# A change to a kernel

A Trainium2 kernel in raw Bass. Each change is traced through the code before it is run; then its result is given, and at the end why.

## The inputs

From the reference program:

~~~python
kernel_name = 'mk_metaformer_d2_conv_nchw128_0a6681'
~~~

The reference program's inputs, by name, type and shape:

~~~text
x: float32 [2, 128, 64, 64]
L0_conv_b1_offw: float32 [2, 128, 1, 1]
L0_conv_b1_offb: float32 [2]
L0_conv_b1_modw: float32 [1, 128, 1, 1]
L0_conv_b1_modb: float32 [1]
L0_conv_b1_regw: float32 [256, 128, 1, 1]
L0_conv_b1_gng: float32 [256]
L0_conv_b1_gnb: float32 [256]
L0_conv_b2_offw: float32 [2, 128, 1, 1]
L0_conv_b2_offb: float32 [2]
L0_conv_b2_modw: float32 [1, 128, 1, 1]
L0_conv_b2_modb: float32 [1]
L0_conv_b2_regw: float32 [256, 128, 1, 1]
L0_conv_b2_gng: float32 [256]
L0_conv_b2_gnb: float32 [256]
L0_conv_b3_offw: float32 [18, 128, 3, 3]
L0_conv_b3_offb: float32 [18]
L0_conv_b3_modw: float32 [9, 128, 3, 3]
L0_conv_b3_modb: float32 [9]
L0_conv_b3_regw: float32 [256, 128, 3, 3]
L0_conv_b3_gng: float32 [256]
L0_conv_b3_gnb: float32 [256]
L0_conv_b4_offw: float32 [98, 128, 7, 7]
L0_conv_b4_offb: float32 [98]
L0_conv_b4_modw: float32 [49, 128, 7, 7]
L0_conv_b4_modb: float32 [49]
L0_conv_b4_regw: float32 [256, 128, 7, 7]
L0_conv_b4_gng: float32 [256]
L0_conv_b4_gnb: float32 [256]
L0_conv_pool_w: float32 [256, 128, 1, 1]
L0_conv_pool_gng: float32 [256]
L0_conv_pool_gnb: float32 [256]
L0_conv_fuse_w: float32 [128, 1280, 1, 1]
L0_conv_fuse_gng: float32 [128]
L0_conv_fuse_gnb: float32 [128]
L0_ffn_router_w: float32 [128, 8]
L0_ffn_router_b: float32 [8]
L0_ffn_expert_w: float32 [8, 128, 128]
L0_ffn_expert_b: float32 [8, 128]
L1_conv_in_proj_w: float32 [512, 128]
L1_conv_dwconv_w: float32 [512, 1, 5, 5]
L1_conv_conv1d_w: float32 [256, 1, 4]
L1_conv_conv1d_b: float32 [256]
L1_conv_x_proj_w: float32 [40, 256]
L1_conv_dt_proj_w: float32 [256, 8]
L1_conv_dt_proj_b: float32 [256]
L1_conv_A_log: float32 [256, 16]
L1_conv_D: float32 [256]
L1_conv_out_proj_w: float32 [128, 256]
L1_conv_ca_fc1_w: float32 [16, 256]
L1_conv_ca_fc2_w: float32 [256, 16]
L1_conv_sa_conv_w: float32 [1, 2, 7]
L1_ffn_gate_w: float32 [64, 128]
L1_ffn_gate_b: float32 [64]
L1_ffn_weight1: float32 [64, 129, 512]
L1_ffn_weight2: float32 [64, 513, 128]
~~~

## The kernel

This version passes the check below. Parts that the changes do not touch are left out, as marked.

~~~python
from contextlib import ExitStack
import numpy as np
import concourse.bass as bass
from concourse import mybir
ALU = mybir.AluOpType
ACT = mybir.ActivationFunctionType
F32 = mybir.dt.float32
I32 = mybir.dt.int32
AX_X = mybir.AxisListType.X
P = 128
B = 2
H = W = 64
L = H * W
N = B * L
TILE = 128
TILES = N // TILE
TPG = 4
GROUPS = TILES // TPG
GPB = GROUPS // B
SPAN = TPG * TILE
O = 256
HALVES = O // P
# ... lines 23 to 34 left out
    def __init__(self, eng, sem, base=0):
        self.eng, self.sem, self.base, self.n = eng, sem, base, 0
# ... lines 37 to 49 left out
    def sb(name, shape, dt=F32):
        return ctx.enter_context(nc.sbuf_tensor(f"{tag}_{name}", shape, dt))
    def pb(name, shape, dt=F32):
        return ctx.enter_context(nc.psum_tensor(f"{tag}_{name}", shape, dt))
    def sem(name):
        held.append(nc.alloc_semaphore(f"{tag}_{name}"))
        return held[-1]
# ... lines 57 to 59 left out
        _, _, sem = tools(nc, ctx, "id")
# ... lines 61 to 70 left out
def table_writer(sp, tables, t):
# ... lines 72 to 84 left out
    def image(b, part, index):
        count = TILES // B // TABLE_PARTS
        r, v, h = index // 4, index // 2 % 2, index % 2
        src = t.tok[b][r * W:(r + 1) * W, part * count:(part + 1) * count, :]
        first = 1 + r - v + 2 * count * part
        dst = quads[b][first:first + 2 * count - 1:2, 1 - h:1 - h + W, v, h]
# ... lines 91 to 100 left out
def convolve(nc, pe, t, c, half, part, parts):
    work = [None, *CONV_TAPS]
    share = -(-len(work) // parts)
    for tap in work[part * share:(part + 1) * share]:
        if tap is None:
            pe.wait_ge(t.patched, KMAX * (2 * c + half) + 1)
            if c > 0 or half > 0:
                pe.wait_ge(t.sorted_out, (c * TPG + 2 * half) * SORTS)
            for second in range(2):
                nc.tensor.matmul(t.conv_ps[:, second, 0:COLS], t.ones[:], t.bias[:], start=second == 0,
                                 stop=False, skip_group_check=second > 0)
            continue
        ky, kx = tap
        middle = tap == (HALO, HALO)
        inner = 2 <= ky <= 4 and 2 <= kx <= 4
        if c == 0 and half == 0 and (ky, kx) == (0, OW_SPLIT):
            pe.wait_ge(t.loaded4[1], 16 * KMAX)
            pe.wait_ge(t.loaded, 16 * OFFSET_LOADS)
        n = COLS if middle else C1 if inner else C3
        if ky == 0:
            pe.wait_ge(t.patched, KMAX * (2 * c + half) + kx + 1)
        for second in (1, 0):
            closes = middle and second == 0
            row = ky + 2 * second
            m = nc.tensor.matmul(t.conv_ps[:, second, 0:n], t.patch[:, kx, row * W:(row + 2) * W],
                                 t.ow[:, ky, kx, 0:n], start=False, stop=closes, skip_group_check=not closes)
            if middle:
                m.then_inc(t.convolved, 1)
# ... lines 129 to 132 left out
def sort(nc, act, t, c, half):
# ... lines 134 to 137 left out
    for j in (2 * half, 2 * half + 1):
        src, dst = t.conv_ps[:, j % 2], t.raw[:, j]
# ... lines 140 to 149 left out
def image_norm(nc, ident, d, tables, t, fu):
    x_dram, eps = d["x"], 1e-6
    RING = 8
    PARTS = 7
    CONV_FROM = (1, 1 + PARTS)
    SHIFTS = {CONV_FROM[half] + i: (half, range(2 * i, min(2 * i + 2, KMAX))) for half in range(2) for i in range(4)}
    with ExitStack() as ctx:
        sb, pb, sem = tools(nc, ctx, "ln0")
# ... lines 158 to 167 left out
        cleared = sem("cleared")
# ... lines 169 to 296 left out
COLS_GN = SLOTS_IN * HALVES
# ... lines 298 to 301 left out
        sb, _, sem = tools(nc, ctx, "fu")
# ... lines 303 to 317 left out
def deformable(nc, d, ident, tables, t, fu, xp_dram, y_dram, stats_sb, mean_sb):
# ... lines 319 to 338 left out
    VT = TPG // 2
# ... lines 340 to 342 left out
    with ExitStack() as ctx:
        sb, pb, sem = tools(nc, ctx, "df")
        base_sb, row_sb, raw, conv_ps = t.base, t.row, t.raw, t.conv_ps
# ... lines 346 to 368 left out
        scale = sb("scale", [P, COLS_GN])
# ... lines 370 to 380 left out
        cleared = sem("cleared")
# ... lines 382 to 418 left out
        def group_loop(eng, unit, after=lambda g, ring, tap: None):
# ... lines 420 to 525 left out
        def _(dve):
# ... lines 527 to 625 left out
            def weights(c, ring):
                own = Tally(dve, steps, c * PER + PER_POSITION + PER_INDEX + PER_FACTOR)
                v = nc.vector
                for k, (m, f) in enumerate(((m_lo, pos), (m_lo, frac), (m_hi, pos), (m_hi, frac))):
                    dst = weight_sb[:, bass.ds(ring, 1), :, :, k].rearrange("p o k j -> p (o j) k")
# ... lines 631 to 828 left out
        def _(act):
# ... lines 830 to 841 left out
            def weigh(g, use, tap, slot):
                act.wait_ge(dealt, g * TAPS + tap + 1)
                act.wait_ge(gathered[slot], (use + 1) * (16 * TPG))
                for v in range(4):
                    if v == 2:
                        act.wait_ge(summed, g * TAPS + tap + SLOTS)
                    for j in range(VT, TPG):
                        src = corners[slot][:, j, v, :]
                        dst = src if v < 2 else part_ps[:, j, v - 2, :]
                        nc.scalar.activation(dst, src, ACT.Copy,
                                             scale=share[slot][:, j - VT, v:v + 1]).then_inc(weighed_a, 1)
# ... lines 853 to 883 left out
            def hidden(at):
# ... lines 885 to 888 left out
                elif at == 10:
                    act.wait_ge(spread, 4)
                    for h in range(HALVES):
                        c = TERMS + h
                        nc.scalar.activation(pooled[:, h:h + 1], mvs[:, c, 0:1], ACT.Relu, bias=shift[:, c:c + 1],
                                             scale=scale[:, c:c + 1]).then_inc(rooted, 1)
# ... lines 895 to 897 left out
                elif k is not None and k < TERMS // 2:
# ... lines 899 to 901 left out
                    for i in (2 * k, 2 * k + 1):
                        nc.scalar.activation(fu.terms[i], fu.terms[i], ACT.Relu, bias=shift[:, i:i + 1],
                                             scale=scale[:, i:i + 1]).then_inc(term_active, 1)
                elif k == TERMS // 2 + 2:
                    act.wait_ge(terms_summed, (f + 1) * (TERMS // 2))
                    nc.scalar.activation(fu.norm0[:, f * SPAN:(f + 1) * SPAN], aside_ps[:], ACT.Identity,
                                         bias=pooled_part[:]).then_inc(fused_done, 1)
# ... lines 909 to 933 left out
        sb, pb, sem = tools(nc, ctx, tag)
# ... lines 935 to 981 left out
def mix_tokens(nc, d, ident, fu, images, norm, x_dram, out_dram):
    E = EXPERTS
    RING = 6
    GROUPS = len(images) * GPB
    with ExitStack() as ctx:
        sb, pb, sem = tools(nc, ctx, "mx")
# ... lines 988 to 1026 left out
        cleared = sem("cleared")
        placed = sem("placed")
        x_loaded = [sem(f"x_loaded{r}") for r in range(RING)]
        active = sem("active")
# ... lines 1031 to 1201 left out
        def _(act):
            act.wait_ge(cleared, 3)
            def activate(g):
                f = held(g)
                nc.scalar.activation(f, f, ACT.Relu, bias=fu.shift_f[image(g)][:],
                                     scale=fu.scale_f[image(g)][:]).then_inc(active, 1)
            def keep_xn(g):
# ... lines 1209 to 1211 left out
                nc.scalar.activation(xn[g % 2][:], chan_ps[:], ACT.Copy).then_inc(xn_kept, 1)
            def keep_gate(g):
# ... lines 1214 to 1216 left out
                nc.scalar.activation(gate_t[:], small_ps[0:TPG * E, P:2 * P], ACT.Copy).then_inc(gate_kept, 1)
            def keep_norm(g):
                act.wait_ge(back2, g + 1)
                nc.scalar.activation(held(g), chan_ps[:], ACT.Copy).then_inc(norm_kept, 1)
# ... lines 1221 to 1223 left out
            def root1(g):
                act.wait_ge(moments1, g + 1)
                nc.scalar.activation(std1[:], mv1[:, :, 1], ACT.Sqrt, bias=eps1[:]).then_inc(rooted1, 1)
            def root2(g):
                act.wait_ge(moments2, g + 1)
                nc.scalar.activation(std2[:], mv2[:, :, 1], ACT.Sqrt, bias=eps2[:]).then_inc(rooted2, 1)
# ... lines 1230 to 1248 left out
        def _(dve):
            v = nc.vector
            own = Tally(dve, steps)
            v.memset(expert_b[:], 0.0).then_inc(cleared, 1)
            v.memset(eps1[:], 1e-5).then_inc(cleared, 1)
            v.memset(eps2[:], 1e-6).then_inc(cleared, 1)
# ... lines 1255 to 1306 left out
            def shift(g):
                dve.wait_ge(routed, g + 1)
                own.done(v.tensor_tensor(logit[:], small_ps[:, 0:TPG * E].rearrange("p (j e) -> p j e", e=E),
                                         router_b[:].unsqueeze(1).broadcast_to([P, TPG, E]), ALU.add))
# ... lines 1311 to 1316 left out
            def rank(g):
                dve.wait_ge(exped, g + 1)
                own.done(v.tensor_reduce(total[:], ez[:], AX_X, ALU.add))
# ... lines 1320 to 1329 left out
                own.done(v.tensor_reduce(peak[:], top[:, :, 0:2], AX_X, ALU.add))
# ... lines 1331 to 1334 left out
            def choose_two(g):
# ... lines 1336 to 1348 left out
                v.tensor_tensor(mine[:], mine[:], pick[:], ALU.add).then_inc(gated, 1)
            def finish(g):
                dve.wait_ge(accumulated, TPG * (g + 1))
                v.tensor_tensor(x[g % RING][:], x[g % RING][:], out_ps[:], ALU.add).then_inc(mixed, 1)
# ... lines 1353 to 1377 left out
def fuse(nc, fu, y_dram, stats_sb, mean_sb, fused):
    b = B - 1
    SETS = 4
    with ExitStack() as ctx:
        sb, pb, sem = tools(nc, ctx, "fb")
# ... lines 1383 to 1385 left out
        scale = sb("scale", [P, COLS_GN])
# ... lines 1387 to 1418 left out
        group_moments(nc, "gm", fu.average, mean, var, fu.gamma, fu.beta, scale, shift, COLS_GN, EPS_GN)
        with ExitStack() as c2:
# ... lines 1421 to 1425 left out
            part = sem2("part")
            part_kept = sem2("part_kept")
            loaded = [sem2(f"loaded{s}") for s in range(SETS)]
            active = sem2("active")
# ... lines 1430 to 1442 left out
            def _(act):
                def keep(g):
                    act.wait_ge(multiplied, g + 1)
                    nc.scalar.activation(fused[:, g * SPAN:(g + 1) * SPAN], fuse_ps[g % 2][:], ACT.Identity,
                                         bias=pooled_part[:]).then_inc(fused_done, 1)
                for h in range(HALVES):
                    c = TERMS + h
                    nc.scalar.activation(pooled[:, h:h + 1], mean[:, c:c + 1], ACT.Relu, bias=shift[:, c:c + 1],
                                         scale=scale[:, c:c + 1]).then_inc(pool_ready, 1)
                act.wait_ge(part, 1)
                nc.scalar.activation(pooled_part[:], part_ps[:, 0:1], ACT.Copy).then_inc(part_kept, 1)
                act.wait_ge(part_kept, 1)
                for g in range(GPB):
                    act.wait_ge(loaded[g % SETS], (g // SETS + 1) * (16 * TERMS))
                    for t in range(TERMS):
                        nc.scalar.activation(y_in[g % SETS][t][:], y_in[g % SETS][t][:], ACT.Relu, bias=shift[:, t:t + 1],
                                             scale=scale[:, t:t + 1]).then_inc(active, 1)
# ... lines 1460 to 1463 left out
            def _(pe):
# ... lines 1465 to 1468 left out
                m.then_inc(part, 1)
                for g in range(GPB):
                    if g >= 2:
                        pe.wait_ge(fused_done, g - 1)
                    for t in range(TERMS):
                        pe.wait_ge(active, g * TERMS + t + 1)
# ... lines 1475 to 1490 left out
class SampleTiles:
    def __init__(self, nc, ctx):
        sb, pb, sem = tools(nc, ctx, "st")
        self.corners = sb("corners", [P, SLOTS, TPG, 4, P])
        self.ow = sb("ow", [P, KMAX, KMAX, COLS])
        self.bias = sb("bias", [1, COLS])
# ... lines 1497 to 1502 left out
        self.conv_ps = pb("conv_ps", [P, 2, 256])
# ... lines 1504 to 1530 left out
CONV1 = 4
SPATIAL = 7
PE_TAPS = 8
POOL_TAPS = 7
def project_and_filter(nc, d, ident, norm, u_dram, total_sb, peak_sb, ztotal_sb, zpeak_sb):
# ... lines 1536 to 1542 left out
    RING = 8
# ... lines 1544 to 1548 left out
    with ExitStack() as ctx:
        sb, pb, sem = tools(nc, ctx, "dw")
        in_w = sb("in_w", [P, ZX * P])
        dw_w = sb("dw_w", [P, ZX, DWK * DWK])
        diag = [sb(f"diag{s}", [P, PE_TAPS, P]) for s in range(2)]
        padded = [sb(f"padded{s}", [P, DWP, DWP]) for s in range(2)]
        aside = [sb(f"aside{s}", [P, SPAN]) for s in range(4)]
        scaled = [sb(f"scaled{s}", [P, SPAN]) for s in range(RING)]
# ... lines 1557 to 1559 left out
        conv_ps = [pb(f"conv_ps{s}", [P, SPAN]) for s in range(4)]
        turn_ps = [pb(f"turn_ps{s}", [P, TPG, P]) for s in range(2)]
        loaded = sem("loaded")
        cleared = sem("cleared")
        projected = sem("projected")
        placed = sem("placed")
        diagonals = sem("diagonals")
        conv_done = sem("conv_done")
        scaled_done = sem("scaled_done")
        consumed = sem("consumed")
        joined = sem("joined")
        filtered = sem("filtered")
# ... lines 1572 to 1588 left out
        def _(sp):
            sp.dma_start(in_w[:], d["in_w"]).then_inc(loaded, 16)
            sp.dma_start(dw_w[:], d["dw_w"]).then_inc(loaded, 16)
            for m in range(CHUNKS):
                blk, b, c = item(m)
                sp.wait_ge(filtered, m + 1)
# ... lines 1595 to 1598 left out
        def _(pool):
            for s in range(2):
                nc.gpsimd.memset(padded[s][:], 0.0).then_inc(cleared, 1)
            for m in range(CHUNKS):
# ... lines 1603 to 1605 left out
                for k in range(1, POOL_TAPS):
                    i = m * POOL_TAPS + k
                    pool.wait_ge(scaled_done, i + 1)
                    if k == 1:
                        nc.gpsimd.tensor_tensor(into, scaled[(i - 1) % RING][:], scaled[i % RING][:],
                                                ALU.add).then_inc(consumed, 2)
                    else:
                        pool.wait_ge(consumed, i)
                        nc.gpsimd.tensor_tensor(into, into, scaled[i % RING][:], ALU.add).then_inc(consumed, 1)
        @block.tensor
        def _(pe):
            pe.wait_ge(loaded, 32)
            pe.wait_ge(cleared, 2)
# ... lines 1619 to 1625 left out
            def convolve(m):
                blk = item(m)[0]
                pe.wait_ge(placed, needs_rows(m))
                pe.wait_ge(diagonals, (blk + 1) * PE_TAPS)
                if m >= 4:
                    pe.wait_ge(filtered, m - 3)
                for k, tap in enumerate(pe_taps):
                    ins = nc.tensor.matmul(conv_ps[m % 4][:], diag[blk % 2][:, k, :], rows_at(m, *tap),
                                           start=(k == 0), stop=(k == PE_TAPS - 1))
                ins.then_inc(conv_done, 1)
            def turn(m):
# ... lines 1637 to 1639 left out
                pe.wait_ge(filtered, m + 1)
# ... lines 1641 to 1643 left out
                for j in range(TPG):
                    ins = nc.tensor.transpose(turn_ps[m % 2][:, j, :], u[m % 4][:, j * TILE:(j + 1) * TILE], ident[:])
                ins.then_inc(turned, 1)
            for m in range(AHEAD):
                project(m)
            for m in range(CHUNKS):
                convolve(m)
# ... lines 1651 to 1657 left out
        def _(act):
            act.wait_ge(loaded, 32)
            act.wait_ge(cleared, 2)
            def diagonal(blk):
                if blk >= 2:
                    act.wait_ge(conv_done, (blk - 1) * GROUPS)
                for k, (ky, kx) in enumerate(pe_taps):
                    t = ky * DWK + kx
                    nc.scalar.activation(diag[blk % 2][:, k, :], ident[:], ACT.Copy,
                                         scale=dw_w[:, blk, t:t + 1]).then_inc(diagonals, 1)
            def place(m):
                c = m % GPB
                act.wait_ge(projected, m + 1)
                if m > 14:
                    act.wait_ge(filtered, m - 14)
                nc.scalar.activation(padded[m // GPB % 2][:, DWH + c * ROWS:DWH + (c + 1) * ROWS, DWH:DWH + W],
                                     image(proj_ps[m % 2]), ACT.Copy).then_inc(placed, 1)
            def scale(m):
                act.wait_ge(placed, needs_rows(m))
                for k, tap in enumerate(pool_taps):
# ... lines 1678 to 1680 left out
                    nc.scalar.activation(image(scaled[i % RING]), rows_at(m, *tap), ACT.Copy,
                                         scale=weight(m, tap)).then_inc(scaled_done, 1)
            def add_up(m):
# ... lines 1684 to 1686 left out
                if not is_z(m):
                    act.wait_ge(filtered, m + 1)
                    nc.scalar.activation(junk[m % 2][:], u[m % 4][:], ACT.Copy,
# ... lines 1690 to 1692 left out
                for j in range(TPG):
                    at = b * (TILES // B) + c * TPG + j
                    ins = nc.scalar.activation(junk[m % 2][:, j * P:(j + 1) * P], turn_ps[m % 2][:, j, :], ACT.Copy,
                                               accum_out=ztotal_sb[:, blk - ZX // 2, at:at + 1])
                ins.then_inc(totalled, 1)
# ... lines 1698 to 1700 left out
            for m in range(CHUNKS):
# ... lines 1702 to 1707 left out
                scale(m)
# ... lines 1709 to 1711 left out
        def _(dve):
# ... lines 1713 to 1721 left out
            for first in range(0, CHUNKS, 2):
                both = (first, first + 1)
                for k, tap in enumerate(v_taps[:-1]):
                    for m in both:
# ... lines 1726 to 1730 left out
                        into = image(conv_ps[m % 4])
                        own.done(v.scalar_tensor_tensor(out=into, in0=rows_at(m, *tap), scalar=weight(m, tap),
                                                        in1=into, op0=ALU.mult, op1=ALU.add))
                    if k in PEAK_AT and first >= BEHIND and is_z(first - BEHIND):
                        peak_z(first - BEHIND + PEAK_AT.index(k))
                for m in both:
                    dve.wait_ge(steps, own.n - 1 if m == first else own.n - 1)
                    dve.wait_ge(consumed, (m + 1) * POOL_TAPS)
                    own.done(v.tensor_tensor(conv_ps[m % 4][:], conv_ps[m % 4][:], aside[m % 4][:], ALU.add))
                for m in both:
# ... lines 1741 to 1745 left out
                    v.scalar_tensor_tensor(out=image(u[m % 4]), in0=rows_at(m, *v_taps[-1]),
                                           scalar=weight(m, v_taps[-1]), in1=image(conv_ps[m % 4]),
                                           op0=ALU.mult, op1=ALU.add).then_inc(filtered, 1)
                for m in both:
                    if is_z(m):
                        continue
                    blk, b, c = item(m)
                    dve.wait_ge(filtered, m + 1)
# ... lines 1754 to 1757 left out
def attention(nc, d, ident, total_sb, peak_sb, ztotal_sb, zpeak_sb, conv1_sb, zs_dram, gate_dram):
    RED = DI // 16
    with ExitStack() as ctx:
        sb, pb, sem = tools(nc, ctx, "at")
        fc1 = sb("fc1", [P, HALVES, RED])
        fc2 = sb("fc2", [RED, DI])
        conv1_w = sb("conv1_w", [P, HALVES, CONV1])
# ... lines 1765 to 1767 left out
        both = sb("both", [RED, B])
# ... lines 1769 to 1794 left out
        def _(sp):
            for dst, src in ((fc1, d["fc1"]), (fc2, d["fc2"]), (conv1_w, d["conv1_w"]),
                             (spatial_w, d["spatial_w"].partition_broadcast(TILES))):
                sp.dma_start(dst[:], src).then_inc(loaded, 16)
# ... lines 1799 to 1809 left out
            for k in range(2):
                for b in range(B):
                    t0 = b * (TILES // B)
                    at = zs_dram[k, b]
                    src = bass.AP(tensor=at.tensor, offset=at.offset, ap=[[P, TILES // B], [1, P + SPATIAL - 1]])
                    sp.dma_start(window[t0:t0 + TILES // B, k, :], src).then_inc(windowed, 16)
# ... lines 1816 to 1819 left out
        def _(pe):
# ... lines 1821 to 1830 left out
            for h in range(HALVES):
                m = nc.tensor.matmul(ps[1][:, h * B:(h + 1) * B], fc2[:, h * P:(h + 1) * P], both[:],
# ... lines 1833 to 1835 left out
        def _(act):
            act.wait_ge(zturned, 2)
            for k in range(2):
                nc.scalar.activation(rows[:, k, :], ps[2 + k][0:TILES, 0:P], ACT.Copy).then_inc(rows_done, 1)
            act.wait_ge(product, 1)
            nc.scalar.activation(hidden[:].rearrange("p k b -> p (k b)"), ps[0][0:RED, 0:2 * B],
                                 ACT.Silu).then_inc(hidden_done, 1)
# ... lines 1843 to 1848 left out
        def _(dve):
# ... lines 1850 to 1852 left out
            own.done(v.tensor_tensor(zmean[:], ztotal_sb[:, 0, :], ztotal_sb[:, 1, :], ALU.add))
# ... lines 1854 to 1856 left out
            for h in range(HALVES):
                own.done(v.tensor_reduce(pooled[:, h, 0, :], total_sb[:, h], AX_X, ALU.add))
# ... lines 1859 to 1862 left out
            v.tensor_tensor(both[:], hidden[:, 0, :], hidden[:, 1, :], ALU.add).then_inc(both_done, 1)
            dve.wait_ge(channel_done, 1)
            dve.wait_ge(loaded, 16 * 4)
            for h in range(HALVES):
                for b in range(B):
                    own.done(v.tensor_scalar(conv1_sb[:, h, b, :], conv1_w[:, h, :], channel[:, h, b:b + 1], None,
                                             ALU.mult))
            dve.wait_ge(windowed, 16 * 2 * B)
            for n in range(2 * SPATIAL):
                k, tap = n // SPATIAL, n % SPATIAL
                src = window[:, k, tap:tap + P]
                if n == 0:
                    v.tensor_scalar(acc[:], src, spatial_w[:, 0:1], None, ALU.mult).then_inc(summed, 1)
                else:
                    dve.wait_ge(summed, n)
                    v.scalar_tensor_tensor(out=acc[:], in0=src, scalar=spatial_w[:, n:n + 1], in1=acc[:],
                                           op0=ALU.mult, op1=ALU.add).then_inc(summed, 1)
            own.settle()
def filter_and_steps(nc, tag, d, b, ident, u_dram, conv1_sb, xs_sb, delta_sb, dut_sb, bt_sb, c_dram):
# ... lines 1882 to 1884 left out
    PARTS = 4
    LP = L // PARTS
    with ExitStack() as ctx:
        sb, pb, sem = tools(nc, ctx, tag)
        u = [sb(f"u{h}", [P, CONV1 - 1 + L]) for h in range(HALVES)]
        conv_b = sb("conv_b", [P, HALVES])
        xproj = sb("xproj", [P, HALVES, BC + DT_RANK])
        dtproj = sb("dtproj", [BC + DT_RANK, DI])
        bias = sb("bias", [P, HALVES])
        one = sb("one", [P, 1])
        low = [sb(f"low{s}", [BC + DT_RANK, SPAN]) for s in range(2)]
        v_sb = [[sb(f"v{s}_{h}", [P, SPAN]) for h in range(HALVES)] for s in range(2)]
        e_sb = [[sb(f"e{s}_{h}", [P, SPAN]) for h in range(HALVES)] for s in range(2)]
        ln_sb = [[sb(f"ln{s}_{h}", [P, SPAN]) for h in range(HALVES)] for s in range(2)]
# ... lines 1899 to 1911 stand in the diff
        lowered = sem("lowered")
        kept = sem("kept")
        stored = [sem(f"stored{s}") for s in range(2)]
        spread = sem("spread")
        valued = sem("valued")
        exped = sem("exped")
        logged = sem("logged")
        bounded = sem("bounded")
        stepped = sem("stepped")
        driven = sem("driven")
        turned = sem("turned")
        turn_kept = sem("turn_kept")
        steps = sem("steps")
# ... lines 1925 to 1930 stand in the diff
                for h in range(HALVES):
                    sp.dma_start(u[h][:, CONV1 - 1 + q * LP:CONV1 - 1 + (q + 1) * LP],
                                 u_dram[h, b, :, q * LP:(q + 1) * LP]).then_inc(u_loaded[q], 16)
            load_u(0)
            sp.dma_start(conv_b[:], d["conv1_b"]).then_inc(loaded, 16)
            sp.dma_start(xproj[:], d["xproj"]).then_inc(loaded, 16)
            sp.dma_start(dtproj[BC:, :], d["dtproj"]).then_inc(loaded, 16)
            sp.dma_start(bias[:], d["dt_b"]).then_inc(loaded, 16)
            for q in range(1, PARTS):
                load_u(q)
            for c in range(GPB):
                sp.wait_ge(kept, c + 1)
                sp.dma_start(c_dram[b, :, cols(c)], low[c % 2][STATES:BC, :]).then_inc(stored[c % 2], 16)
            for s in range(2):
                sp.wait_ge(stored[s], 16 * (GPB // 2))
        @block.tensor
        def _(pe):
            pe.wait_ge(loaded, 16 * 4)
# ... lines 1949 to 1959 stand in the diff
                    pe.wait_ge(valued, 4 * c)
                for h in range(HALVES):
                    nc.tensor.matmul(delta_ps[h][:], dtproj[BC:, h * P:(h + 1) * P], low[c % 2][BC:, :],
                                     start=True, stop=True).then_inc(spread, 1)
            def turn(c):
                for j in range(TPG):
                    nc.tensor.transpose(bt_ps[:, c * TPG + j, :], low[c % 2][0:STATES, j * TILE:(j + 1) * TILE],
                                        ident[0:STATES, 0:STATES])
                pe.wait_ge(driven, HALVES * (c + 1))
                for q in range(2):
                    if c >= 1:
                        pe.wait_ge(turn_kept, 2 * (c - 1) + q + 1)
                    for j in range(2):
                        at = (2 * q + j) * TILE
                        for h in range(HALVES):
# ... lines 1975 to 1998 stand in the diff
                    act.wait_ge(spread, HALVES * (c - 1))
                    act.wait_ge(turned, 2 * (c - 1))
                    act.wait_ge(stored[c % 2], 16 * (c // 2))
                nc.scalar.activation(low[c % 2][:], low_ps[0:BC + DT_RANK, :], ACT.Copy).then_inc(kept, 1)
            def soften(c):
                s = c % 2
                if c >= 2:
                    act.wait_ge(stepped, HALVES * (c - 1))
                for h in range(HALVES):
                    act.wait_ge(spread, HALVES * c + h + 1)
                    nc.scalar.activation(v_sb[s][h][:], delta_ps[h][:], ACT.Identity,
                                         bias=bias[:, h:h + 1]).then_inc(valued, 1)
                    nc.scalar.activation(e_sb[s][h][:], delta_ps[h][:], ACT.Abs,
                                         bias=bias[:, h:h + 1]).then_inc(valued, 1)
                for h in range(HALVES):
                    act.wait_ge(valued, 4 * c + 2 * h + 2)
                    nc.scalar.activation(e_sb[s][h][:], e_sb[s][h][:], ACT.Exp, scale=-1.0).then_inc(exped, 1)
                for h in range(HALVES):
                    act.wait_ge(exped, HALVES * c + h + 1)
                    nc.scalar.activation(ln_sb[s][h][:], e_sb[s][h][:], ACT.Ln, bias=one[:]).then_inc(logged, 1)
            def keep_turned(c):
                for q in range(2):
                    act.wait_ge(turned, 2 * c + q + 1)
# ... lines 2022 to 2033 stand in the diff
                keep_turned(c)
                if c + 2 < GPB:
                    soften(c + 2)
            nc.scalar.activation(bt_sb[:], bt_ps[:], ACT.Copy).then_inc(turn_kept, 1)
            act.wait_ge(turn_kept, 2 * GPB + 1)
        @block.vector
        def _(dve):
            v = nc.vector
            both = range(HALVES)
            own = Tally(dve, steps)
            v.memset(one[:], 1.0).then_inc(one_set, 1)
# ... lines 2045 to 2065 stand in the diff
                    dve.wait_ge(exped, HALVES * c + h + 1)
                    if c >= 1:
                        dve.wait_ge(stepped, HALVES * (c - 1) + h + 1)
                    own.done(v.tensor_scalar(poly[h][:], e_sb[s][h][:], SERIES[0], SERIES[1], ALU.mult, ALU.add))
                for term in (0.0, *SERIES[2:]):
                    for h in both:
                        dve.wait_ge(steps, own.n - 1)
                        own.done(v.scalar_tensor_tensor(out=poly[h][:], in0=poly[h][:], scalar=term,
                                                        in1=e_sb[s][h][:], op0=ALU.add, op1=ALU.mult))
                for h in both:
                    v.tensor_scalar(large[h][:], e_sb[s][h][:], LIMIT, None, ALU.is_ge).then_inc(bounded, 1)
                for h in both:
                    dve.wait_ge(logged, HALVES * c + h + 1)
                    dve.wait_ge(bounded, HALVES * c + h + 1)
                    dve.wait_ge(steps, own.n - 1)
                    own.done(v.copy_predicated(poly[h][:], large[h][:], ln_sb[s][h][:]))
                for h in both:
                    dve.wait_ge(steps, own.n - 1 + h)
                    v.scalar_tensor_tensor(out=delta_sb[:, h, cols(c)], in0=v_sb[s][h][:], scalar=0.0,
                                           in1=poly[h][:], op0=ALU.max, op1=ALU.add).then_inc(stepped, 1)
                own.settle()
# ... lines 2087 to 2092 stand in the diff
                for h in range(HALVES):
                    pool.wait_ge(stepped, HALVES * c + h + 1)
                    nc.gpsimd.tensor_tensor(du[c % 2][:, h, :], delta_sb[:, h, cols(c)], xs_sb[:, h, cols(c)],
                                            ALU.mult).then_inc(driven, 1)
            pool.wait_ge(driven, HALVES * GPB)
CHUNK = 1024
TPC = CHUNK // TILE
def scan(nc, tag, d, b, ident, delta_sb, dut_sb, bt_sb, c_dram):
    CHUNKS = L // CHUNK
    LANES = STATES * HALVES
    RING = 4
    LAST = TPC - 1
    with ExitStack() as ctx:
        sb, pb, sem = tools(nc, ctx, tag)
# ... lines 2107 to 2150 left out
        def _(act):
# ... lines 2152 to 2154 left out
            def prepare(ch, n, s):
                k = ch * STATES + n
                act.wait_ge(turned, k * HALVES + 2)
                for j in range(LAST):
                    t = ch * TPC + j
                    nc.scalar.activation(product[s][:, j, :], dut_sb[:, t, :], ACT.Copy,
                                         scale=bt_sb[:, t, bass.ds(n, 1)]).then_inc(multiplied, 1)
                for h in range(HALVES):
                    u = k * HALVES + h
                    act.wait_ge(scanned, u + 1)
                    nc.scalar.activation(decay[2 * s + h][:], delta_sb[:, h, ch * CHUNK:(ch + 1) * CHUNK], ACT.Exp,
                                         scale=a_sb[:, h, bass.ds(n, 1)]).then_inc(decayed, 1)
# ... lines 2167 to 2183 left out
        def _(dve):
# ... lines 2185 to 2200 left out
            def advance(ch, n, s):
                k = ch * STATES + n
                for h in range(HALVES):
# ... lines 2204 to 2208 left out
                    v.tensor_tensor_scan(out=state[2 * s + h][:], data0=decay[2 * s + h][:], data1=drive_ps[h][:],
                                         initial=carry[:, bass.ds(n, 1), h], op0=ALU.mult,
                                         op1=ALU.add).then_inc(scanned, 1)
# ... lines 2212 to 2274 left out
def gate_and_project(nc, tag, d, b, ident, xs_sb, yt_sb, u_dram, gate_dram, x_dram, out_dram):
    with ExitStack() as ctx:
        sb, pb, sem = tools(nc, ctx, tag)
# ... lines 2278 to 2290 left out
        active = sem("active")
# ... lines 2292 to 2298 left out
        def cols(c):
            return slice(c * SPAN, (c + 1) * SPAN)
        @block.sync
        def _(sp):
            def load_z(c):
                sp.dma_start(z[:, :, cols(c)], u_dram[HALVES:2 * HALVES, b, :, cols(c)].rearrange("h p n -> p h n"))\
# ... lines 2305 to 2319 left out
            for c in range(GPB):
                sp.wait_ge(summed, c + 1)
                sp.dma_start(out_dram[b, :, cols(c)], x[:, cols(c)]).then_inc(stored, 16)
            sp.wait_ge(stored, 16 * GPB)
        @block.vector
        def _(dve):
            v = nc.vector
            def weigh(c):
                dve.wait_ge(att_loaded[min(c, 1)], 16)
                dve.wait_ge(z_loaded[c], 16)
                v.tensor_tensor(z[:, :, cols(c)], z[:, :, cols(c)],
                                att[:, cols(c)].unsqueeze(1).broadcast_to([P, HALVES, SPAN]),
                                ALU.mult).then_inc(weighed, 1)
            def mix(c):
# ... lines 2334 to 2337 left out
                for h in range(HALVES):
                    v.scalar_tensor_tensor(out=gated[s][:, h, :], in0=xs_sb[:, h, cols(c)], scalar=skip[:, h:h + 1],
                                           in1=y_ps[s][:, h, :], op0=ALU.mult, op1=ALU.add).then_inc(skipped, 1)
                dve.wait_ge(active, c + 1)
                dve.wait_ge(skipped, HALVES * (c + 1))
                v.tensor_tensor(gated[s][:], z[:, :, cols(c)], gated[s][:], ALU.mult).then_inc(mixed, 1)
            def finish(c):
                dve.wait_ge(product, c + 1)
                dve.wait_ge(x_loaded[c // 2], 16)
                v.tensor_tensor(x[:, cols(c)], x[:, cols(c)], out_ps[c % 2][:], ALU.add).then_inc(summed, 1)
# ... lines 2348 to 2357 left out
        def _(act):
            for c in range(GPB):
                act.wait_ge(weighed, c + 1)
                nc.scalar.activation(z[:, :, cols(c)], z[:, :, cols(c)], ACT.Silu).then_inc(active, 1)
# ... lines 2362 to 2387 left out
def convolutions(nc, d, ident, x2, x3):
# ... lines 2389 to 2395 left out
    with ExitStack() as ctx:
        sb, _, _ = tools(nc, ctx, "l1")
        conv1_sb = sb("conv1", [P, HALVES, B, CONV1])
        stats_sb = sb("stats", [P, len(BRANCHES), HALVES, (GROUPS + 1) * 6])
        mean_sb = sb("mean", [P, B])
        with ExitStack() as c1:
# ... lines 2402 to 2413 left out
            attention(nc, d, ident, total_sb, peak_sb, ztotal_sb, zpeak_sb, conv1_sb, zs_dram, gate_dram)
        for b in range(B):
            sweep(nc)
            with ExitStack() as c1:
                sb1, _, _ = tools(nc, c1, f"l1i{b}")
                xs_sb = sb1("xs", [P, HALVES, L])
                dut_sb = sb1("dut", [P, TILES // B, DI])
                with ExitStack() as c2:
# ... lines 2422 to 2424 left out
                    filter_and_steps(nc, f"ss{b}", d, b, ident, u_dram, conv1_sb, xs_sb, delta_sb, dut_sb, bt_sb,
                                     c_dram)
                    scan(nc, f"sc{b}", d, b, ident, delta_sb, dut_sb, bt_sb, c_dram)
                gate_and_project(nc, f"gp{b}", d, b, ident, xs_sb, dut_sb, u_dram, gate_dram, x2, x3)
# ... lines 2429 to 2438 left out
def norm_and_choose(nc, d, ident, x_dram, tok_sb, chosen, pooled_sb, w1, w2, w_loaded):
    eps = 1e-5
    RING, BANKS, CHANS = 8, 3, 4
    TPI = TILES // B
    with ExitStack() as ctx:
        sb, pb, sem = tools(nc, ctx, "ch")
# ... lines 2445 to 2454 left out
        scaled = sb("scaled", [P, L])
# ... lines 2456 to 2467 left out
        cleared = sem("cleared")
# ... lines 2469 to 2481 left out
        scaled_done = sem("scaled_done")
# ... lines 2483 to 2492 left out
        def _(pool):
            nc.gpsimd.memset(gate_w[:], 0.0).then_inc(cleared, 1)
        @block.sync
        def _(sp):
# ... lines 2497 to 2501 left out
            sp.wait_ge(cleared, 1)
# ... lines 2503 to 2565 left out
        def _(act):
            def root(k):
                act.wait_ge(moments, k + 1)
                nc.scalar.activation(std[:, k % 2, :], mv[:, k % 2, :, 1], ACT.Sqrt, bias=eps_sb[:])\
                    .then_inc(rooted, 1)
            def keep_chan(k):
# ... lines 2572 to 2574 left out
                nc.scalar.activation(chan_sb[k % CHANS][:], chan_ps[k % 2][:], ACT.Copy).then_inc(chan_kept, 1)
            def bias(c):
                act.wait_ge(product, c + 1)
                nc.scalar.activation(prob[:, c * SPAN:(c + 1) * SPAN], logit_ps[c % 2][:], ACT.Identity,
                                     bias=gate_b[:]).then_inc(kept, 1)
            act.wait_ge(constant, 1)
            for k in range(GROUPS):
# ... lines 2582 to 2586 left out
                if k >= 4 and k % B == 0:
                    bias(k // B - 2)
            keep_chan(GROUPS - 1)
            bias(GPB - 2)
            bias(GPB - 1)
            act.wait_ge(peaked, 1)
            nc.scalar.activation(prob[:], prob[:], ACT.Exp, bias=peak[:], accum_out=total[:]).then_inc(exped, 1)
            act.wait_ge(scales, 1)
            act.wait_ge(exped, 1)
            nc.scalar.activation(scaled[:], prob[:], ACT.Copy, scale=total[:]).then_inc(scaled_done, 1)
            for t in range(TPI):
# ... lines 2598 to 2600 left out
                nc.scalar.activation(chosen_tok[t % 2][:], turn_ps[t % 2], ACT.Copy).then_inc(turn_kept, 1)
            act.wait_ge(pooled, TPI)
            for b in range(B):
                nc.scalar.activation(pooled_sb[:, b, :], pool_ps[b][:, 0:SPECIALISTS],
                                     ACT.Copy).then_inc(pooled_kept, 1)
            act.wait_ge(pooled_kept, B)
        @block.vector
        def _(dve):
# ... lines 2609 to 2652 left out
            dve.wait_ge(scaled_done, 1)
            v.scalar_tensor_tensor(out=chosen[:], in0=taken[:], scalar=0.0, in1=scaled[:], op0=ALU.is_lt,
                                   op1=ALU.mult).then_inc(picked, 1)
            dve.wait_ge(picked, 1)
def specialists(nc, d, ident, pooled_sb, back_sb, w1, w2, w_loaded):
    ROWS = B * EPG
    with ExitStack() as ctx:
        sb, pb, sem = tools(nc, ctx, "sx")
# ... lines 2661 to 2670 left out
        cleared = sem("cleared")
# ... lines 2672 to 2675 left out
        active = sem("active")
# ... lines 2677 to 2693 left out
        def _(pool):
            pool.wait_ge(cleared, B + 1)
# ... lines 2696 to 2704 left out
        def _(pe):
# ... lines 2706 to 2712 left out
            def turn(g, s):
                pe.wait_ge(pre_done, g + 3)
                pe.wait_ge(active, g + 1)
# ... lines 2716 to 2719 left out
            def second(g, s):
                pe.wait_ge(active, g + 3)
# ... lines 2722 to 2737 left out
        def _(dve):
            v = nc.vector
            v.memset(apart[:], 0.0).then_inc(cleared, 1)
            for b in range(B):
                v.memset(back_sb[b][:], 0.0).then_inc(cleared, 1)
            dve.wait_ge(cleared, 1)
# ... lines 2744 to 2749 left out
            def bias_first(g, s):
# ... lines 2751 to 2753 left out
                v.tensor_tensor(pre[s][:], hid_ps[s][0:ROWS, :], bias1[:, g, :], ALU.add).then_inc(pre_done, 1)
            def bias_second(g, s):
# ... lines 2756 to 2758 left out
                v.tensor_tensor(out_sb[s][:], out_ps[s][0:B, :], bias2[:, g * EPG * P:(g + 1) * EPG * P],
                                ALU.add).then_inc(out_done, 1)
# ... lines 2761 to 2766 left out
        def _(act):
            act.sem_inc(active, 2)
            for g in range(EGROUPS):
# ... lines 2770 to 2773 left out
                nc.scalar.activation(hid[s][:].rearrange("p j r -> p (j r)"), turn_ps[s][:, 0:HCH * ROWS],
                                     ACT.Gelu).then_inc(active, 1)
def give_back(nc, chosen, back_sb, x_dram, out_dram):
    with ExitStack() as ctx:
        sb, pb, sem = tools(nc, ctx, "gb")
# ... lines 2779 to 2785 left out
        PARTS = L // (2 * SPAN)
        @block.sync
        def _(sp):
            for b in range(B):
                for q in range(PARTS):
                    n = b * PARTS + q
# ... lines 2792 to 2826 left out
        sb, _, sem = tools(nc, ctx, "l1f")
# ... lines 2828 to 2843 left out
        sb, _, _ = tools(nc, ctx, "main")
        ident = sb("ident", [P, P])
# ... lines 2846 to 2866 left out
def laid_out(i):
# ... lines 2868 to 2870 left out
    for name, key in (("b4", "ow4"), ("b3", "ow3"), ("b1", "ow1"), ("b2", "ow2")):
        cols = conv_columns(i[f"{c}{name}_offw"], i[f"{c}{name}_modw"])
# ... lines 2873 to 2935 left out
~~~

## The check

Each version is built for the chip and then run in the instruction-level simulator with its race detector on. The run must end, and the outputs must be finite and agree with the reference within bounds. A version can fail by a data race, a semaphore race, a deadlock, NaN or inf, wrong values, a read of memory that it has not written, or a refusal by the build. The simulator fills memory that was never written with NaN and refuses most reads of bytes that still belong to an earlier tile.

## Change 1, to the kernel above

~~~diff
--- before.py
+++ after.py
@@ -1899,13 +1899,20 @@
         poly = [pb(f"poly{h}", [P, SPAN]) for h in range(HALVES)]
         large = [sb(f"large{h}", [P, SPAN], I32) for h in range(HALVES)]
         du = [sb(f"du{s}", [P, HALVES, SPAN]) for s in range(2)]
+        diag = sb("diag", [P, CONV1, P])
+        scaled = [sb(f"scaled{s}", [P, LP]) for s in range(2)]
         low_ps = pb("low_ps", [P, SPAN])
         delta_ps = [pb(f"delta_ps{h}", [P, SPAN]) for h in range(HALVES)]
         dut_ps = [pb(f"dut_ps{s}", [P, 2, DI]) for s in range(2)]
         bt_ps = pb("bt_ps", [P, TILES // B, STATES])
         u_loaded = [sem(f"u_loaded{q}") for q in range(PARTS)]
         cleared = sem("cleared")
+        diagonals = sem("diagonals")
+        filtered = sem("filtered")
+        active_pe = sem("active_pe")
         tapped = sem("tapped")
+        tapped_pool = sem("tapped_pool")
+        scaled_done = sem("scaled_done")
         active = sem("active")
         loaded = sem("loaded")
         one_set = sem("one_set")
@@ -1925,6 +1932,8 @@
         block = ctx.enter_context(nc.Block())
         def cols(c):
             return slice(c * SPAN, (c + 1) * SPAN)
+        def conv_ps(c):
+            return dut_ps[c % 2][:].rearrange("p j d -> p (j d)")
         @block.sync
         def _(sp):
             def load_u(q):
@@ -1949,11 +1958,20 @@
             def project(c):
                 if c >= 1:
                     pe.wait_ge(kept, c)
-                pe.wait_ge(active, HALVES * (c * SPAN // LP + 1))
+                pe.wait_ge(active_pe, c + 1)
+                pe.wait_ge(active, c * SPAN // LP + 1)
                 for h in range(HALVES):
                     m = nc.tensor.matmul(low_ps[0:BC + DT_RANK, :], xproj[:, h, :], xs_sb[:, h, cols(c)],
                                          start=(h == 0), stop=(h == HALVES - 1))
                 m.then_inc(lowered, 1)
+            def convolve(c):
+                pe.wait_ge(u_loaded[c * SPAN // LP], 16 * HALVES)
+                if c >= 2:
+                    pe.wait_ge(active_pe, c - 1)
+                for k in range(CONV1):
+                    m = nc.tensor.matmul(conv_ps(c), diag[:, k, :], u[0][:, c * SPAN + k:c * SPAN + k + SPAN],
+                                         start=(k == 0), stop=(k == CONV1 - 1))
+                m.then_inc(filtered, 1)
             def widen(c):
                 pe.wait_ge(kept, c + 1)
                 if c >= 1:
@@ -1975,24 +1993,41 @@
                             t = nc.tensor.transpose(dut_ps[q][:, j, h * P:(h + 1) * P], du[c % 2][:, h, at:at + TILE],
                                                     ident[:])
                     t.then_inc(turned, 1)
+            pe.wait_ge(cleared, HALVES)
+            pe.wait_ge(diagonals, CONV1)
+            convolve(0)
+            convolve(1)
             project(0)
             widen(0)
             project(1)
+            widen(1)
+            for c in range(2, GPB):
+                convolve(c)
+            pe.wait_ge(active_pe, GPB)
             for c in range(GPB):
-                if c + 1 < GPB:
+                if 0 < c and c + 1 < GPB:
                     widen(c + 1)
                 if c + 2 < GPB:
                     project(c + 2)
                 turn(c)
         @block.scalar
         def _(act):
+            for k in range(CONV1):
+                nc.scalar.activation(diag[:, k, :], ident[:], ACT.Copy,
+                                     scale=conv1_sb[:, 0, b, k:k + 1]).then_inc(diagonals, 1)
             act.wait_ge(loaded, 16 * 4)
             act.wait_ge(one_set, 1)
             def silu(q):
-                for h in range(HALVES):
-                    act.wait_ge(tapped, (q + 1) * CONV1 * HALVES - HALVES + h + 1)
-                    part = xs_sb[:, h, q * LP:(q + 1) * LP]
-                    nc.scalar.activation(part, part, ACT.Silu, bias=conv_b[:, h:h + 1]).then_inc(active, 1)
+                for c in range(q * LP // SPAN, (q + 1) * LP // SPAN):
+                    act.wait_ge(filtered, c + 1)
+                    nc.scalar.activation(xs_sb[:, 0, cols(c)], conv_ps(c), ACT.Silu,
+                                         bias=conv_b[:, 0:1]).then_inc(active_pe, 1)
+                if q == 0:
+                    act.wait_ge(tapped, CONV1)
+                else:
+                    act.wait_ge(tapped_pool, q * CONV1)
+                part = xs_sb[:, 1, q * LP:(q + 1) * LP]
+                nc.scalar.activation(part, part, ACT.Silu, bias=conv_b[:, 1:2]).then_inc(active, 1)
             def keep_low(c):
                 act.wait_ge(lowered, c + 1)
                 if c >= 2:
@@ -2022,12 +2057,14 @@
                     at = c * TPG + 2 * q
                     nc.scalar.activation(dut_sb[:, at:at + 2, :], dut_ps[q][:], ACT.Copy).then_inc(turn_kept, 1)
             silu(0)
+            nc.scalar.preload_act_table_set("natural_log_exp_and_others")
             keep_low(0)
             soften(0)
             keep_low(1)
             soften(1)
             for q in range(1, PARTS):
                 silu(q)
+            nc.scalar.preload_act_table_set("natural_log_exp_and_others")
             for c in range(GPB):
                 if c + 2 < GPB:
                     keep_low(c + 2)
@@ -2045,21 +2082,17 @@
             for h in both:
                 v.memset(u[h][:, 0:CONV1 - 1], 0.0).then_inc(cleared, 1)
             dve.wait_ge(cleared, HALVES)
-            n = 0
-            for q in range(PARTS):
-                dve.wait_ge(u_loaded[q], 16 * HALVES)
-                for k in range(CONV1):
-                    for h in both:
-                        src = u[h][:, q * LP + k:q * LP + k + LP]
-                        dst = xs_sb[:, h, q * LP:(q + 1) * LP]
-                        w = conv1_sb[:, h, b, k:k + 1]
-                        if k == 0:
-                            ins = v.tensor_scalar(dst, src, w, None, ALU.mult)
-                        else:
-                            dve.wait_ge(tapped, n - HALVES + 1)
-                            ins = v.scalar_tensor_tensor(out=dst, in0=src, scalar=w, in1=dst, op0=ALU.mult, op1=ALU.add)
-                        ins.then_inc(tapped, 1)
-                        n += 1
+            dve.wait_ge(u_loaded[0], 16 * HALVES)
+            dst = xs_sb[:, 1, 0:LP]
+            for k in range(CONV1):
+                src = u[1][:, k:k + LP]
+                w = conv1_sb[:, 1, b, k:k + 1]
+                if k == 0:
+                    v.tensor_scalar(dst, src, w, None, ALU.mult).then_inc(tapped, 1)
+                else:
+                    dve.wait_ge(tapped, k)
+                    v.scalar_tensor_tensor(out=dst, in0=src, scalar=w, in1=dst, op0=ALU.mult,
+                                           op1=ALU.add).then_inc(tapped, 1)
             for c in range(GPB):
                 s = c % 2
                 for h in both:
@@ -2087,6 +2120,23 @@
             dve.wait_ge(stepped, HALVES * GPB)
         @block.gpsimd
         def _(pool):
+            n = 0
+            for q in range(1, PARTS):
+                pool.wait_ge(u_loaded[q], 16 * HALVES)
+                dst = xs_sb[:, 1, q * LP:(q + 1) * LP]
+                for k in range(CONV1):
+                    src = u[1][:, q * LP + k:q * LP + k + LP]
+                    w = conv1_sb[:, 1, b, k:k + 1]
+                    if k == 0:
+                        nc.gpsimd.tensor_scalar(dst, src, w, None, ALU.mult).then_inc(tapped_pool, 1)
+                        continue
+                    if n >= 2:
+                        pool.wait_ge(tapped_pool, (n - 2) // (CONV1 - 1) * CONV1 + (n - 2) % (CONV1 - 1) + 2)
+                    nc.gpsimd.tensor_scalar(scaled[n % 2][:], src, w, None, ALU.mult).then_inc(scaled_done, 1)
+                    n += 1
+                    pool.wait_ge(scaled_done, n)
+                    pool.wait_ge(tapped_pool, (q - 1) * CONV1 + k)
+                    nc.gpsimd.tensor_tensor(dst, dst, scaled[(n - 1) % 2][:], ALU.add).then_inc(tapped_pool, 1)
             for c in range(GPB):
                 if c >= 2:
                     pool.wait_ge(turned, 2 * (c - 1))
~~~

### Trace

1. The hunks in order.
 - Allocation: SBUF `diag` [P,4,128] and `scaled0/1` [P,1024]; semaphores `diagonals`, `filtered`, `active_pe`, `tapped_pool`, `scaled_done`.
 - `conv_ps(c)`: a view of `dut_ps[c % 2]`.
 - PE: `project` waits on `active_pe` and a rescaled `active`. `convolve(c)` is new, the prologue is reordered, and `widen(1)` moves forward.
 - ACT: builds `diag`. `silu(q)` reads PSUM for half 0 and works in place on half 1. Two table preloads are added.
 - DVE: keeps only half 1 of part 0, four increments of `tapped`.
 - Pool: half 1 of parts 1 to 3, from `u[1]` through `scaled` into `xs_sb[:, 1]`, counted by `tapped_pool` and `scaled_done`.

2. Constants: L = 4096, SPAN = 512, GPB = 8, PARTS = 4, LP = 1024, CONV1 = 4, HALVES = 2. SBUF growth is 2 KiB + 8 KiB per partition. The outer allocations are partly left out, so no total can be formed. PSUM gets no new tensor: poly 2, low 1, delta 2, dut 2, bt 1 make eight banks. `dut_ps` is 2*256 fp32 = 512 values, one bank, so a 512-column matmul output fits.

3. `diag`: is it written before PE reads it? ACT issues four Copies with `scale=conv1_sb[:, 0, b, k:k + 1]`, a [P,1] pointer. PE does `pe.wait_ge(diagonals, CONV1)` before `convolve(0)`. `conv1_sb` comes from `attention`, whose last printed DVE line is `own.settle()`. Closed.

4. `convolve(c)` reads `u[0][:, c*512+k : c*512+k+512]`. For c = 0, k = 0 it reads columns 0..511. Columns 0..2 are the memset, covered by `pe.wait_ge(cleared, HALVES)`; the rest is part 0, columns 3..1026, covered by `u_loaded[0]`. For c = 1, k = 3 it reads 515..1026, still part 0. For c = 2 it reads from 1024, using parts 0 and 1; PE waited for `u_loaded[0]` at c = 0 and waits for `u_loaded[1]` here. For c = 7, k = 3 it ends at 4098, the last column of 4099. Closed.

5. PSUM reuse: `convolve(2)` writes `dut_ps0` again after `active_pe >= 1`, which is ACT's read of c = 0. `convolve(7)` waits for 6, the read of c = 5. `turn(0)` writes `dut_ps` only after `pe.wait_ge(active_pe, GPB)`. While ACT reads one of the two, PE may write the other, which is another bank. The matmuls start with `start=(k == 0)` on a bank holding no other open group. Closed.

6. Is there a cycle between PE and ACT? PE: conv 0, 1; project(0) needs `active_pe >= 1` and `active >= 1`. ACT `silu(0)` needs `filtered` 1 and 2 and `tapped` 4, all reachable. `keep_low(0)` takes `lowered` 1, and widen(0) gives `spread` 2 for `soften(0)`. project(1) needs `kept` 1 and `active_pe` 2. `keep_low(1)` follows; widen(1) needs `kept` 2 and `valued` 4, both given without it, then `soften(1)` finishes. `silu(1)` needs `filtered` 3 and 4 and `tapped_pool` 4. convolve(4) needs `active_pe` 3, which the first activation of `silu(1)` gives. `silu(3)` needs `filtered` 8 and `tapped_pool` 12. PE then passes `active_pe` 8.

7. Main loop: at c = 0 PE does project(2), giving `lowered` 3, then turn(0), which needs `driven` 2. `keep_low(2)` needs `turned` 2 from that turn. Pool reaches its `du` loop after its taps, which wait only for loads and itself; DVE reaches `stepped` 2 from `exped` and `logged` of c = 0. At c = 1 widen(2) takes `kept` 3. No cycle is found.

8. `project(c)` reads both halves. Half 0 is covered by `active_pe >= c + 1`, half 1 by `active >= c*512//1024 + 1`: c = 1 gives 1, c = 2 gives 2, c = 7 gives 4. Pool's `du` read of `xs_sb` follows through `stepped`, `exped`, `spread`, `kept`, `lowered` from that same project. Closed.

9. DVE, part 0: each tap waits `tapped >= k`, so the in-place chain is ordered, and `act.wait_ge(tapped, CONV1)` waits for all four. Reads of `u[1]` columns 0..1026 follow `cleared` and `u_loaded[0]`. Closed.

10. Pool's own counts. q = 1: k = 0 makes `tapped_pool` 1; the adds for k = 1, 2, 3 wait for 1, 2, 3 and make 2, 3, 4. Before `scaled[0]` is written at n = 2 the wait is 0*4 + 0 + 2 = 2, the add that read n = 0. At n = 3 it is 3; at n = 4 it is 4; at n = 8 (q = 3, k = 3) it is 2*4 + 0 + 2 = 10, the add of n = 6. `scaled_done` covers each temporary.
 Could the k = 0 multiply of q = 2 satisfy ACT's wait for 4 ahead of the fourth increment? The Trainium skill's GPSIMD page says each core takes instructions in order and an instruction completes when all eight are done, so the earlier completes no later. The values close.

11. Who writes the bytes that Pool reads from `u[1]`? Part q goes to columns 3 + q*1024 onward. At q = 1, k = 0 Pool reads `u[1][:, 1024:2048]`. Columns 1024, 1025 and 1026 belong to part 0, written by `load_u(0)` with `.then_inc(u_loaded[q], 16)` on `u_loaded[0]`. Pool's first lines are `for q in range(1, PARTS)` and `pool.wait_ge(u_loaded[q], 16 * HALVES)`, so it waits for `u_loaded[1]` alone. k = 1 reads from 1025 and k = 2 from 1026, overlapping too; k = 3 starts at 1027 and is clear.

12. Is there an indirect order? SP issues `load_u(0)`, four small loads, then `load_u(1)` with no wait between. The Trainium skill's DMA page states that completion is not FIFO per issuing engine and that the same queue does not order two DMAs; only the first one's completion semaphore does. Pool's other waits before this read are none: `tapped_pool` and `scaled_done` are its own. PE and DVE wait for `u_loaded[0]`, but pass nothing to Pool before that point. The removed DVE loop began at q = 0 and so had this wait first. The suspicion stands. At q = 2 the boundary columns are part 1, already awaited; q = 3 likewise.

13. Remaining places: Pool's `tensor_scalar` and `tensor_tensor` operands are all SBUF, legal. The preload call's definition is not printed; it sits before Exp and Ln, and changes no tensor.

14. Ranking: no deadlock, bank conflict or wrong count was found. The one fault is the unordered read of `u[1]` columns 1024..1026 against part 0's load, present on every schedule as a missing edge even if part 0 usually lands first. The forecast is a data race report. The doubt left is whether the detector treats two loads from one queue as ordered.

Verdict before the run: it fails with a data race (chance of passing: 22 in 100).

### Result

The version passed the check. It also gave the right result on a Trainium2 chip.

## Why change 1 passed

A near version was refused by the build:

~~~text
ValueError: I-54234: Engine Pool is invalid for TensorScalarPtr instruction. Must be DVE. A scalar_tensor_tensor runs only on the Vector engine (DVE), and the compiler refuses the program. Use nc.vector.scalar_tensor_tensor
  line 2890, in build: convolutions(nc, d, ident, x2, x3)
  line 2468, in convolutions: filter_and_steps(nc, f"ss{b}", d, b, ident, u_dram, conv1_sb, xs_sb, delta_sb, dut_sb, bt_sb,
  line 2119, in filter_and_steps: @block.gpsimd
  line 2131, in _: nc.gpsimd.scalar_tensor_tensor(out=dst, in0=src, scalar=w, in1=dst, op0=ALU.mult,
~~~

From that version to this one:

~~~diff
--- before.py
+++ after.py
@@ -1901,4 +1901,5 @@
         du = [sb(f"du{s}", [P, HALVES, SPAN]) for s in range(2)]
         diag = sb("diag", [P, CONV1, P])
+        scaled = [sb(f"scaled{s}", [P, LP]) for s in range(2)]
         low_ps = pb("low_ps", [P, SPAN])
         delta_ps = [pb(f"delta_ps{h}", [P, SPAN]) for h in range(HALVES)]
@@ -1912,4 +1913,5 @@
         tapped = sem("tapped")
         tapped_pool = sem("tapped_pool")
+        scaled_done = sem("scaled_done")
         active = sem("active")
         loaded = sem("loaded")
@@ -2119,4 +2121,5 @@
         @block.gpsimd
         def _(pool):
+            n = 0
             for q in range(1, PARTS):
                 pool.wait_ge(u_loaded[q], 16 * HALVES)
@@ -2127,8 +2130,12 @@
                     if k == 0:
                         nc.gpsimd.tensor_scalar(dst, src, w, None, ALU.mult).then_inc(tapped_pool, 1)
-                    else:
-                        pool.wait_ge(tapped_pool, (q - 1) * CONV1 + k)
-                        nc.gpsimd.scalar_tensor_tensor(out=dst, in0=src, scalar=w, in1=dst, op0=ALU.mult,
-                                                       op1=ALU.add).then_inc(tapped_pool, 1)
+                        continue
+                    if n >= 2:
+                        pool.wait_ge(tapped_pool, (n - 2) // (CONV1 - 1) * CONV1 + (n - 2) % (CONV1 - 1) + 2)
+                    nc.gpsimd.tensor_scalar(scaled[n % 2][:], src, w, None, ALU.mult).then_inc(scaled_done, 1)
+                    n += 1
+                    pool.wait_ge(scaled_done, n)
+                    pool.wait_ge(tapped_pool, (q - 1) * CONV1 + k)
+                    nc.gpsimd.tensor_tensor(dst, dst, scaled[(n - 1) % 2][:], ALU.add).then_inc(tapped_pool, 1)
             for c in range(GPB):
                 if c >= 2:
~~~

The Pool block was the easiest place to break. Half 1 of parts 1 to 3 moved from DVE to Pool, where the old tap was one fused `v.scalar_tensor_tensor`. The near version kept that as `nc.gpsimd.scalar_tensor_tensor(out=dst, ...)` and the build refused it: "Engine Pool is invalid for TensorScalarPtr instruction. Must be DVE." The rule comes from the message. Here the tap is `nc.gpsimd.tensor_scalar` into `scaled[n % 2]`, then `nc.gpsimd.tensor_tensor(dst, dst, scaled[(n - 1) % 2][:], ALU.add)`.

The split needs two orders of its own. `pool.wait_ge(scaled_done, n)` puts the product before the add. The `if n >= 2` wait frees the slot: n = 2 waits for `tapped_pool` 2, n = 8 for 10, each being the add that read n - 2. `pool.wait_ge(tapped_pool, (q - 1) * CONV1 + k)` orders the sum in `dst`.

One edge is still not in the code: at q = 1 Pool reads `u[1]` columns 1024 to 1026, filled by `load_u(0)`, after `pool.wait_ge(u_loaded[q], 16 * HALVES)` for part 1 only. The check did not report it. Likely the detector takes `load_u(0)` as covered here by the full count of the later `load_u(1)` on the same queue; no message says so. The DMA page does not order two DMAs of one queue in general, but it says that each engine's semaphore increment is a strongly ordered write, which lands only after every earlier write from that engine. Both loads span 128 partitions with the same shape, so by that page's rule each runs on all 16 engines, and the full count of `u_loaded[1]` then also implies that part 0 has landed. Its warning about completion order concerns a later DMA on fewer engines than the earlier one.

The trace in hindsight. Steps 11 and 12 rightly found that Pool never waits for `u_loaded[0]`. Step 12 then cited the non-FIFO rule without the strongly ordered increment beside it and without comparing the engine counts of the two loads, so it took the order as absent where the page's own account supplies it. Step 14 went wrong in turning this into a reported race. It assumed that the detector applies the DMA page's rule that completion is not FIFO per issuing engine, and its own last line left that open. Nothing printed shows how the detector treats `load_u(0)` and `load_u(1)`, both on `sp.dma_start`. What the code did show is that part 0 is issued first, with four other loads between, so finite right values were to be expected even with the edge missing.

Step 13 was too thin: "operands are all SBUF, legal" tests the memory but not whether Pool may run the instruction, the point on which the near version fell. The printed pair of plain operations in place of DVE's fused one pointed there.

The counts in steps 2, 4 to 8 and 10 recount correctly.

To carry over. When vector work moves to Pool, check each instruction type for that engine and the slot and product waits that a split adds. When a reader overlaps the previous load's columns, record the missing wait on that load, then compare the engines of the two loads: by the DMA page a later full count covers the earlier load only if it comes from every engine that the earlier load used. Hold apart whether the checker reports it between DMAs of one queue.
